# A change to a kernel

A Trainium2 kernel in raw Bass. Each change is traced through the code before it is run; then its result is given, and at the end why.

## The inputs

From the reference program:

~~~python
kernel_name = 'mk_gnn_preln_d2_gnn_r8_91cdb6'
~~~

The reference program's inputs, by name, type and shape:

~~~text
x: float32 [6250, 128]
src: int32 [206250]
dst: int32 [206250]
edge_attr_50: float32 [206250, 50]
edge_type_3: int32 [206250]
node_type_3: int32 [6250]
L0_gnn_emb_table: float32 [3, 128]
L0_gnn_W: float32 [3, 128, 128]
L0_gnn_att_src: float32 [3, 128]
L0_gnn_att_dst: float32 [3, 128]
L0_gnn_bias: float32 [3, 128]
L1_gnn_fW1: float32 [50, 128]
L1_gnn_fb1: float32 [128]
L1_gnn_fW2: float32 [128, 128]
L1_gnn_fb2: float32 [128]
L1_gnn_dW: float32 [128, 128]
L1_gnn_db: float32 [128]
L1_gnn_uW1: float32 [128, 128]
L1_gnn_ub1: float32 [128]
L1_gnn_uW2: float32 [128, 128]
L1_gnn_ub2: float32 [128]
~~~

## The kernel

This version passes the check below. Parts that the changes do not touch are left out, as marked.

~~~python
import numpy as np
import concourse.bass as bass
from concourse import mybir
from contextlib import ExitStack
N, D, NT, RBF = 6250, 128, 3, 50
E = 206250
P = 128
CH = 6
UE = CH * P
SL = 6
NU = -(-E // (UE * SL)) * SL
TURNS = NU // SL
UNITS = -(-E // UE)
REST = UNITS - (TURNS - 1) * SL
REST_CH = -(-(E - (UNITS - 1) * UE) // P)
EP = NU * UE
W = 32
KEYS = NT * W
G = 7
TILES = -(-N // P)
GROUPS = TILES // G
GN = G * P
NP = TILES * P
NW = NP + W
PASSES = NP // W
ROW = D + 1 + NT
TQ = NU // 3
SLOPE = 0.2
EPS = 1e-5
STEP = 2.0 ** 50
assert TILES % G == 0 and TQ <= P and GN // 2 <= 512
fp32, bf16 = mybir.dt.float32, mybir.dt.bfloat16
i32, u16 = mybir.dt.int32, mybir.dt.uint16
ALU, ACT, AX = mybir.AluOpType, mybir.ActivationFunctionType, mybir.AxisListType
def gather(eng, out, table, idx, done):
    eng.indirect_dma_start(out=out, out_offset=None, in_=table[:, :],
                           in_offset=bass.IndirectOffsetOnAxis(ap=idx, axis=0)).then_inc(done, 16)
# ... lines 38 to 51 stand in the diff
        self.ubase = sb("ubase", [P, NU])
        self.base = sb("base", [P, NU])
        self.base_i = sb("base_i", [P, NU], i32)
        self.wide = sb("wide", [P, 1])
        self.narrow = sb("narrow", [P, 1])
        self.passes = sb("passes", [P, 1], i32)
        self.sweep = sb("sweep", [P, 1])
# ... lines 59 to 71 stand in the diff
        body(0, 0, True)
        with eng.Fori(0, (GROUPS - 1) // 2) as i:
            body(2 * i + 1, 1, False)
            body(2 * i + 2, 0, False)
    return run
def prepare(nc, h, a, acc, state, typ, table, project):
    with ExitStack() as ctx:
        sb = lambda name, shape, dt=fp32: ctx.enter_context(nc.sbuf_tensor("pr_" + name, shape, dt))
        pb = lambda name, n=1024: ctx.enter_context(nc.psum_tensor("pr_" + name, [P, n], fp32))
        sem = lambda name: ctx.enter_context(nc.semaphore("pr_" + name))
# ... lines 82 to 85 left out
        score = sb("score", [P, 2 * NT])
        nt_i, nt1h = sb("nt_i", [3, GN], i32), sb("nt1h", [3, GN])
        x, relu, rows, xt = sb("x", [P, 2, G, D]), sb("relu", [P, G, D]), sb("rows", [P, 2, G, ROW]), sb("xt", [P, GN])
# ... lines 89 to 91 left out
        (cst_in, dst_in, typ_in, w_in, att_in, emb_in, nt_in) = (sem(k) for k in "cst_in dst_in typ_in w_in att_in emb_in nt_in".split())
        x_in, out_done, rows_free = ([sem(f"{k}{s}") for s in range(2)] for k in ("x_in", "out_done", "rows_free"))
        (s_lims, s_dst, s_turned, s_cols, s_spread, s_steps, s_weights, s_score, s_const, s_filled, s_onehot, s_emb, s_stats, s_var, s_dev,
         s_inv, s_shift, s_relu, s_feat, s_turn, s_xt, s_scores, s_acc, s_as, s_begun, s_blank) = (sem(k) for k in (
# ... lines 96 to 98 left out
        def _(sp):
            def types(g):
                sp.dma_start(nt_i[:, :], a["node_type_3"][0:1, bass.ds(g * GN, GN)].to_broadcast([3, GN])).then_inc(nt_in, 16)
# ... lines 102 to 104 left out
            sp.dma_start(h.cst[:, :], a["cst"][:, :]).then_inc(cst_in, 16)
# ... lines 106 to 115 left out
            with sp.Fori(0, (GROUPS - 3) // 2) as i:
                for k in range(2):
# ... lines 118 to 121 left out
                    sp.dma_start(x[:, s, :, :], a["x"][bass.ds(g + 2, 1), :, :, :].rearrange("o p t f -> (o p) t f")).then_inc(x_in[s], 16)
# ... lines 123 to 125 left out
        def _(pool):
            pool.sem_inc(rows_free[0], 1)
            pool.sem_inc(rows_free[1], 1)
            for k, (part, value) in enumerate(((state[0:64, :, NP:NW], 0.0), (acc[:, :, NP:NW], 0.0), (state[64:P, :, :], 1.0))):
                if k:
                    pool.wait_ge(s_filled, k)
                pool.memset(part, value).then_inc(s_filled, 1)
            pool.wait_ge(s_filled, 3)
            def store(g, s, count, first):
                if not first:
                    pool.wait_ge(out_done[1 - s], 16 * count)
                    pool.sem_inc(rows_free[1 - s], 1)
                pool.wait_ge(s_feat, g + 1)
                pool.wait_ge(s_as, g + 1)
                pool.dma_start(table[bass.ds(g * GN, GN), :].rearrange("(t p) r -> p t r", p=P), rows[:, s, :, :]).then_inc(out_done[s], 16)
# ... lines 141 to 146 left out
        def _(pe):
# ... lines 148 to 152 left out
            def turn(g, s):
                pe.wait_ge(s_feat, g + 1)
                for t in range(G):
                    last = nc.tensor.transpose(ps_x[:, t * P:(t + 1) * P], rows[:, s, t, 0:D], h.ident)
                last.then_inc(s_turn, 1)
# ... lines 158 to 221 left out
        def _(dve):
# ... lines 223 to 233 left out
            def group(g, s, count, before, first=False):
# ... lines 235 to 239 left out
                nc.vector.tensor_scalar(nt1h[:, :], nt_i[:, :], h.kind[0:3, :], None, ALU.is_equal).then_inc(s_onehot, 1)
                dve.wait_ge(x_in[s], 16 * count + 16)
# ... lines 242 to 245 left out
                dve.sem_inc(s_begun, 1)
# ... lines 247 to 267 left out
            nc.vector.tensor_copy(score[:, :], ps_s[:, 0:2 * NT]).then_inc(s_score, 1)
# ... lines 269 to 285 left out
            nc.vector.tensor_copy(h.ubase[:, :], ps_l[:, 0:NU]).then_inc(s_steps, 1)
            dve.wait_ge(s_steps, 1)
            nc.vector.tensor_tensor(span[:, :], ps_l[:, 512:512 + NU], h.ubase[:, :], ALU.subtract).then_inc(s_steps, 1)
# ... lines 289 to 298 left out
def start_pass(nc, dve, h, r, steps, key_ready, begun, rel, typ=None, less_key=None):
# ... lines 300 to 314 left out
    if typ is None:
        done[0] += 1
        dve.sem_inc(steps, 1)
# ... lines 318 to 323 left out
    dve.sem_inc(begun, 1)
def pass_count(eng, h):
    return eng.value_load(h.passes[0:1, 0:1], min_val=1, max_val=PASSES)
def bases(nc, engine, h, first, count):
    return nc.values_load_multi_w_load_instructions(h.base_i[0:1, bass.ds(first, count)], engines=[engine],
                                                    min_val=0, max_val=N,
                                                    skip_runtime_bounds_check_because="a destination is a node, a padding edge's is N")[1]
def turns(eng, body):
    body(0, True, SL)
# ... lines 333 to 387 stand in the diff
    with ExitStack() as ctx:
        sb = lambda name, shape, dt=fp32: ctx.enter_context(nc.sbuf_tensor("ae_" + name, shape, dt))
        pb = lambda name, n=512: ctx.enter_context(nc.psum_tensor("ae_" + name, [P, n], fp32))
        sem = lambda name: ctx.enter_context(nc.semaphore("ae_" + name))
        idx = [sb(f"idx{v}", [P, LOAD * CH], i32) for v in range(LOADS)]
        xg = sb("xg", [P, XS, CH, ROW])
# ... lines 394 to 403 left out
        rise = sb("rise", [64, 2, KEYS])
        by_key = sb("by_key", [KEYS, D + 1])
        ps_tz, ps_c, ps_k, ps_a = (pb("ps_" + k) for k in "tz c k a".split())
        ps_y = project.ring[:, 0:1024]
        ps_m = [project.ring[:, 1024 + 512 * b:1536 + 512 * b] for b in range(2)]
        ps_z = ps_tz[:, P:P + KEYS]
        HALF = CH // 2 * KEYS
        scores = ps_y[:, :].rearrange("p (h k) -> p h k", h=2)[:, :, 0:HALF]
# ... lines 412 to 417 stand in the diff
         s_less, s_rescale, s_sub, s_e, s_sum, s_by_key, s_back, s_scaled, s_den) = (sem("s_" + k) for k in (
             "oh pick score dst raw masked upper leaky high turned highk z new rise less rescale sub e sum by_key back scaled den").split())
        row_ps, row_out, row_max, merged = (sem(k) for k in "row_ps row_out row_max merged".split())
        den_out = [sem(f"den_out{t}") for t in range(NT)]
        row_banks = (ps_a[:, :], ps_k[:, :]), (ps_y[:, 0:512], ps_y[:, 512:1024]), (ps_m[0], ps_m[1])
        block = ctx.enter_context(nc.Block())
        def kv(ap):
            return ap.rearrange("p (t n) -> p t n", t=NT)
        def den_row(eng, t):
            eng.dma_start(project.den[0:TILES, t, :], state[64:65, t, 0:NP].rearrange("o (j p) -> o j p", p=P)).then_inc(den_out[t], 16)
        @block.sync
# ... lines 429 to 435 stand in the diff
            for t in range(NT):
# ... lines 437 to 443 stand in the diff
            with act.Fori(0, GROUPS) as g:
                for t in range(NT):
                    act.wait_ge(row_ps, g * NT + t + 1)
                    for k in range(2):
                        last = nc.scalar.copy(state[0:64, t, bass.ds(g * GN + k * (GN // 2), GN // 2)], row_banks[t][k][0:64, 0:GN // 2])
                    last.then_inc(row_out, 1)
            with act.Fori(0, pass_count(act, h)) as r:
# ... lines 451 to 455 left out
                def copy_sums(n, fresh):
                    if not fresh:
                        act.wait_ge(s_back, n - 1)
                    act.wait_ge(s_sum, n + XS)
                    nc.scalar.copy(by_key[:, :], ps_k[0:KEYS, 0:D + 1]).then_inc(s_by_key, 1)
                def uppers(n):
                    act.wait_ge(s_masked, n)
                    nc.scalar.activation(upper[:, :].rearrange("p (h k) -> p h k", h=2), scores, ACT.Relu, scale=1.0 - SLOPE).then_inc(s_upper, 1)
# ... lines 464 to 476 left out
                def turn(i, first, count):
                    for s in range(count):
                        n = r * UNITS + i * SL + s + 1
                        lag1, lag2, lag3 = (not (first and s < k) for k in (1, 2, 3))
                        if lag1:
                            uppers(n - 1)
                        elsewhere(s, i * SL + s)
                        if lag3:
                            copy_sums(n - 3, first and s == 3)
                        if lag2:
                            exps(n - 2, s - 2)
                        raw(n, s, first and s == 0)
                        if lag2:
                            rescales(s - 2)
# ... lines 491 to 504 left out
            act.dma_start(h.first_x, a["x"][0, :, :, :]).then_inc(project.first_in, 16)
        @block.tensor
        def _(pe):
            pe.sem_inc(s_sum, XS)
# ... lines 509 to 518 left out
            with pe.Fori(0, pass_count(pe, h)) as r:
                def sums(n, s, chunks, fresh, count=CH):
# ... lines 521 to 526 left out
                    if count - 1 in chunks:
                        last.then_inc(s_sum, 1)
                def back(n, fresh):
# ... lines 530 to 533 left out
                    nc.tensor.matmul(ps_a[64:65, KEYS:2 * KEYS], by_key[:, D:D + 1], h.ident[0:KEYS, 0:KEYS], start=True, stop=True).then_inc(s_back, 1)
                def turned(n):
                    pe.wait_ge(s_high, n)
                    nc.tensor.transpose(ps_tz[0:KEYS, 0:P], high[:, :], h.ident).then_inc(s_turned, 1)
                def targets(n, base, fresh):
                    if not fresh:
                        pe.wait_ge(s_raw, n - 1)
                    nc.tensor.matmul(kv(ps_c[:, 0:KEYS]), h.ones[0:1, :], state[0:1, :, bass.ds(base, W)], start=True, stop=True).then_inc(s_dst, 1)
# ... lines 542 to 549 left out
                def turn(i, first, count):
                    base = bases(nc, mybir.EngineType.PE, h, i * SL, count)
                    for s in range(count):
                        n = r * UNITS + i * SL + s + 1
                        lag1, lag2, lag3 = (not (first and s < k) for k in (1, 2, 3))
                        if lag2:
                            highest_row(n - 2)
                        if lag3:
                            sums(n - 3, s - 3, range(0, CH // 2), first and s == 3)
                        if lag2:
                            maxima(n - 2, s - 2)
                        targets(n, base[s], first and s == 0)
                        if lag3:
                            sums(n - 3, s - 3, range(CH // 2, CH), False)
                            back(n - 3, first and s == 3)
                        if lag1:
                            turned(n - 1)
                pe.wait_ge(key_ready, r + 1)
                pe.sem_inc(begun, 1)
# ... lines 569 to 582 left out
            pe.wait_ge(project.loaded, 48)
            pe.wait_ge(merged, 1)
            project.first(nc, acc, 0, 0)
            project.pair(nc, acc, 0)
            project.pair(nc, acc, 1)
        @block.vector
        def _(dve):
            nc.vector.memset(rise[:, :, :], 0.0).then_inc(rise_zero, 1)
            with dve.Fori(0, pass_count(dve, h)) as r:
                def types(unit):
# ... lines 593 to 600 stand in the diff
                    nc.vector.tensor_reduce(out=sc[:, s % 2, :], in_=pick[:, :, :], op=ALU.add, axis=AX.X).then_inc(s_score, 1)
                def mask(n, s):
                    dve.wait_ge(s_raw, n)
                    nc.vector.scalar_tensor_tensor(out=scores, in0=off[:, s % 2, :, :].rearrange("p (h c) k -> p h (c k)", h=2), scalar=-1.0,
                                                   in1=scores, op0=ALU.mult, op1=ALU.add).then_inc(s_masked, 1)
                def leaky(n, s):
                    dve.wait_ge(s_upper, n)
                    nc.vector.scalar_tensor_tensor(out=by_half[s % 3], in0=scores, scalar=SLOPE, in1=upper[:, :].rearrange("p (h k) -> p h k", h=2),
# ... lines 609 to 612 left out
                def highest_key(n):
                    dve.wait_ge(s_turned, n)
                    nc.vector.tensor_reduce(out=high_k[:, :], in_=ps_tz[0:KEYS, 0:P], op=ALU.max, axis=AX.X).then_inc(s_highk, 1)
                def raise_max(n, base):
# ... lines 617 to 619 left out
                    nc.vector.tensor_tensor(kv(new), kv(ps_z[32:33, 0:KEYS]), m, ALU.max).then_inc(s_new, 1)
# ... lines 621 to 628 left out
                def scale(n, s, base, fresh, final):
# ... lines 630 to 633 left out
                    nc.vector.tensor_tensor(acc[:, :, win], acc[:, :, win], kv(rescale[s % 2]), ALU.mult)
# ... lines 635 to 637 left out
                def add_sums(n, base, final):
                    win = bass.ds(base, W)
                    if final:
                        dve.wait_ge(s_scaled, 2 * r + final)
# ... lines 642 to 654 stand in the diff
                        mask(n - 1, s - 1)
                    if merge:
                        add_sums(n - 4, base(4), max(late - 2, 0))
                    if rescaled:
                        scale(n - 3, s - 3, base(3), fresh and s == 3, late > 1)
                    if chain:
                        leaky(n - 1, s - 1)
                    if weigh:
# ... lines 663 to 683 stand in the diff
            for t in range(1, NT):
                nc.vector.tensor_tensor(project.bias[:, 0, :], project.bias[:, 0, :], project.bias[:, t, :], ALU.add).then_inc(project.summed, 1)
                dve.wait_ge(project.summed, t)
HALVES = ((0, 4), (4, G))
PAIRS = ((0, 1), (2, 3), (4, 5), (6,))
class Project:
# ... lines 690 to 696 stand in the diff
        sp.dma_start(self.w[:, :, :], a["L0_gnn_W"].rearrange("t i o -> i t o")).then_inc(self.loaded, 16)
        sp.dma_start(self.dw[:, :], a["L1_gnn_dW"][:, :]).then_inc(self.loaded, 16)
        sp.dma_start(self.bias[:, :, :], a["L0_gnn_bias"].rearrange("(o t) f -> o t f", o=1).to_broadcast([P, NT, D])).then_inc(self.loaded, 16)
    def part(self, j, t):
# ... lines 701 to 720 left out
class Sources:
    def __init__(self, nc, ctx):
        self.idx = [ctx.enter_context(nc.sbuf_tensor(f"ce_idx{v}", [P, LOAD * CH], i32)) for v in range(LOADS)]
        self.idx_in = [ctx.enter_context(nc.semaphore(f"ce_idx_in{v}")) for v in range(LOADS)]
# ... lines 725 to 728 left out
def finish_attention(nc, h, a, acc, table, y, project, sources):
    with ExitStack() as ctx:
        sb = lambda name, shape, dt=fp32: ctx.enter_context(nc.sbuf_tensor("fa_" + name, shape, dt))
        pb = lambda name: ctx.enter_context(nc.psum_tensor("fa_" + name, [P, 1024], fp32))
        sem = lambda name: ctx.enter_context(nc.semaphore("fa_" + name))
# ... lines 734 to 741 left out
        x_in, stored = ([sem(f"{k}{s}") for s in range(n)] for k, n in (("x_in", GROUPS), ("stored", 2)))
        (s_den, s_inverted, db_in, epsilon, s_bias, s_xb, s_scaled, s_part, s_stats, s_var,
         s_dev, s_inv, s_shift, s_relu, s_y, s_turned, s_ht, s_hd, s_hdc) = (sem(k) for k in (
# ... lines 745 to 747 left out
        def rows(g):
            return x[:, g - 1, :, :] if g else h.first_x
        @block.sync
        def _(sp):
            def load_x(g):
                sp.dma_start(rows(g), a["x"][g, :, :, :]).then_inc(x_in[g], 16)
            def store(g):
                sp.wait_ge(s_hdc, g + 1)
                sp.dma_start(table[g * GN:(g + 1) * GN, :].rearrange("(t p) r -> p t r", p=P), hd[:, g % 2, :, :]).then_inc(stored[g % 2], 16)
            for g in range(1, 4):
                load_x(g)
            sp.dma_start(db[:, :], a["L1_gnn_db"].rearrange("(o f) -> o f", o=1).to_broadcast([P, D])).then_inc(db_in, 16)
# ... lines 760 to 767 left out
        def _(pool):
            def add_bias(g):
                if g:
                    pool.wait_ge(x_in[g], 16)
                else:
                    pool.wait_ge(project.first_in, 16)
# ... lines 774 to 777 left out
            def add_scaled(g):
                for k, (a0, a1) in enumerate(HALVES):
                    pool.wait_ge(s_bias, 2 * g - 1 + k)
                    pool.wait_ge(s_scaled, 2 * g - 1 + k)
                    nc.gpsimd.tensor_tensor(rows(g)[:, a0:a1, :], rows(g)[:, a0:a1, :], scaled[:, g % 2, a0:a1, :], ALU.add).then_inc(s_xb, 1)
            def add_relu(g):
                pool.wait_ge(s_relu, 2 * g + 2)
                nc.gpsimd.tensor_tensor(y[:, g, :, :], rows(g), relu[:, g % 2, :, :], ALU.add).then_inc(s_y, 1)
            pool.wait_ge(project.summed, NT - 1)
# ... lines 787 to 796 left out
        def _(pe):
# ... lines 798 to 807 left out
            def turn(g, k):
                a0, a1 = HALVES[k]
                pe.wait_ge(s_relu, 2 * g + k + 1)
                if g:
                    pe.wait_ge(s_ht, 2 * g - 1 + k)
                for j in range(a0, a1):
                    last = nc.tensor.transpose(ps_h[:, j * P:(j + 1) * P], relu[:, g % 2, j, :], h.ident)
                last.then_inc(s_turned, 1)
            def messages(g):
                for k, (a0, a1) in enumerate(HALVES):
                    pe.wait_ge(s_ht, 2 * g + k + 1)
                    if g:
                        pe.wait_ge(s_hdc, g)
                    else:
                        pe.wait_ge(s_inverted, 2)
                    for j in range(a0, a1):
                        last = nc.tensor.matmul(ps_m[:, j * P:(j + 1) * P], ht[:, j * P:(j + 1) * P], project.dw[:, :], start=True, stop=True)
                    last.then_inc(s_hd, 1)
# ... lines 826 to 848 left out
        def _(act):
            def scale_first(g, k):
                act.wait_ge(project.firsts, 2 * g + k + 1)
# ... lines 852 to 880 left out
        def _(dve):
            def combine(g, run):
                for t in range(1 if g else 0, NT):
                    for k in run:
                        j = g * G + k
                        half = 1 if k < HALVES[0][1] else 2
                        if t == 0:
                            dve.wait_ge(project.firsts, 2 * g + half)
                        if t == 1:
                            dve.wait_ge(project.pairs, project.pair_of(j) + 1)
                        if t == (1 if g else 0):
                            dve.wait_ge(s_xb, 2 * g + half)
# ... lines 893 to 896 left out
            def store_messages(g):
# ... lines 898 to 900 left out
                nc.vector.tensor_tensor(hd[:, g % 2, :, :], ps_m[:, 0:GN].rearrange("p (t f) -> p t f", t=G),
                                        db[:, :].unsqueeze(1).to_broadcast([P, G, D]), ALU.add).then_inc(s_hdc, 1)
            def group(g):
# ... lines 904 to 912 left out
                if g == 0:
                    nc.vector.reciprocal(r[:, :, 2 * G:TILES], ps_den[:, :, 2 * G:TILES]).then_inc(s_inverted, 1)
# ... lines 915 to 934 left out
            for g in range(GROUPS):
                group(g)
            g = GROUPS - 1
# ... lines 938 to 944 stand in the diff
        sem = lambda name: ctx.enter_context(nc.semaphore("ce_" + name))
        H = UE // 2
        fw1, fb1, fw2, fb2 = sb("fw1", [RBF, D]), sb("fb1", [D, 1]), sb("fw2", [D, D]), sb("fb2", [P, D])
        xg = sb("xg", [P, XS, CH, D])
        ea = sb("ea", [RBF, LOADS, LOAD * UE])
        hid = sb("hid", [P, 2, UE])
        msg = sb("msg", [P, 3, CH, D])
        hot = sb("hot", [P, 3, CH, W])
        rel = h.plan
        ps_h = pb("ps_h")
        ps_f = [pb(f"ps_f{b}") for b in range(2)]
        ps_a = [pb(f"ps_a{b}", 512) for b in range(2)]
# ... lines 957 to 962 stand in the diff
        @block.sync
        def _(sp):
            sp.dma_start(fw1[:, :], a["L1_gnn_fW1"][:, :]).then_inc(w_in, 16)
            sp.dma_start(fb1[:, :], a["L1_gnn_fb1"].rearrange("(f o) -> f o", o=1)).then_inc(w_in, 16)
            sp.dma_start(fw2[:, :], a["L1_gnn_fW2"][:, :]).then_inc(w_in, 16)
            sp.dma_start(fb2[:, :], a["L1_gnn_fb2"].rearrange("(o f) -> o f", o=1).to_broadcast([P, D])).then_inc(w_in, 16)
            update.load(sp, a)
            def attributes(r, i, v):
# ... lines 971 to 977 stand in the diff
            with act.Fori(0, pass_count(act, h)) as r:
                def turn(i, first, count):
                    for s in range(count):
                        n, b = r * UNITS + i * SL + s + 1, s % 2
                        act.wait_ge(s_hid, n + XS)
                        if not (first and s < 2):
                            act.wait_ge(s_flt, n - 2)
                        nc.scalar.activation(hid[:, b, :].rearrange("p (k e) -> p k e", k=2), ps_h[:, :].rearrange("p (k e) -> p k e", k=2)[:, :, 0:H],
                                             ACT.Silu, bias=fb1[:, :]).then_inc(s_act, 1)
# ... lines 987 to 993 stand in the diff
            pe.wait_ge(w_in, 64)
            with pe.Fori(0, pass_count(pe, h)) as r:
                def filters(n, s, fresh):
                    b = s % 2
                    pe.wait_ge(s_act, n)
                    if not fresh:
                        pe.wait_ge(s_msg, n - 2 + XS)
# ... lines 1001 to 1003 left out
                def sums(n, s, fresh, count=CH):
                    if not fresh:
                        pe.wait_ge(s_acc, n - 2)
                    pe.wait_ge(s_msg, n + XS)
                    for c in range(count):
                        last = nc.tensor.matmul(ps_a[s % 2][:, 0:W], msg[:, s % 3, c, :], hot[:, s % 3, c, :], start=(c == 0), stop=(c == count - 1))
                    last.then_inc(s_sum, 1)
                def turn(i, first, count):
                    for s in range(count):
                        n = r * UNITS + i * SL + s + 1
                        if not (first and s < 1):
                            pe.wait_ge(s_act, n - 1)
                        if s % LOAD == 0:
                            pe.wait_ge(ea_in[s // LOAD], 16 * (r * TURNS + i + 1))
                        for k in range(2):
                            q = (2 * (s % LOAD) + k) * H
                            last = nc.tensor.matmul(ps_h[:, k * 512:k * 512 + H], fw1[:, :], ea[:, s // LOAD, q:q + H], start=True, stop=True)
                        last.then_inc(s_hid, 1)
                        if not (first and s < 1):
                            filters(n - 1, (s - 1) % SL, first and s < 3)
                        if not (first and s < 3):
                            sums(n - 3, (s - 3) % SL, first and s < 5)
# ... lines 1026 to 1032 left out
        def _(dve):
            dve.sem_inc(s_msg, XS)
            nc.vector.memset(h.sweep[:, :], 0.0).then_inc(cleared, 1)
            nc.vector.memset(acc[:, :], 0.0).then_inc(cleared, 1)
            dve.wait_ge(cleared, 2)
            dve.wait_ge(w_in, 64)
            with dve.Fori(0, pass_count(dve, h)) as r:
                def one_hot(unit, s):
# ... lines 1041 to 1052 stand in the diff
                    if not fresh:
# ... lines 1054 to 1060 stand in the diff
                        n, v = r * UNITS + i * SL + s + 1, (s - 1) % SL
                        if not (first and s < 4):
# ... lines 1063 to 1076 stand in the diff
class Update:
    def __init__(self, nc, ctx):
        sb = lambda name, shape: ctx.enter_context(nc.sbuf_tensor("up_" + name, shape, fp32))
        self.w1, self.b1, self.w2, self.b2 = sb("w1", [D, D]), sb("b1", [D, 1]), sb("w2", [D, D]), sb("b2", [P, D])
        self.loaded = ctx.enter_context(nc.semaphore("up_loaded"))
    def load(self, sp, a):
# ... lines 1083 to 1085 left out
        sp.dma_start(self.b2[:, :], a["L1_gnn_ub2"].rearrange("(o f) -> o f", o=1).to_broadcast([P, D])).then_inc(self.loaded, 16)
def finish(nc, h, acc, update, y, out):
    with ExitStack() as ctx:
        sb = lambda name, shape, dt=fp32: ctx.enter_context(nc.sbuf_tensor("fi_" + name, shape, dt))
        pb = lambda name: ctx.enter_context(nc.psum_tensor("fi_" + name, [P, 1024], fp32))
        sem = lambda name: ctx.enter_context(nc.semaphore("fi_" + name))
        hid = sb("hid", [P, 2, GN])
        ps_u, ps_y = [pb(f"ps_u{s}") for s in range(2)], [pb(f"ps_y{s}") for s in range(2)]
        (out_done, s_u, s_hid, s_v, s_bias, s_y) = (sem(k) for k in "out_done u hid v bias y".split())
        half = GN // 2
        block = ctx.enter_context(nc.Block())
        @block.sync
        def _(sp):
            with sp.Fori(0, GROUPS) as g:
                sp.wait_ge(s_y, g + 1)
                sp.dma_start(out[bass.ds(g * GN, GN), :].rearrange("(t p) f -> p t f", p=P),
                             y[:, bass.ds(g, 1), :, :].rearrange("p o t f -> p (o t) f")).then_inc(out_done, 16)
            sp.wait_ge(out_done, 16 * GROUPS)
        @block.tensor
        def _(pe):
# ... lines 1106 to 1117 left out
            pe.wait_ge(update.loaded, 64)
# ... lines 1119 to 1128 left out
        def _(act):
            act.wait_ge(update.loaded, 64)
            def hidden(g, s, fresh):
# ... lines 1132 to 1134 left out
                nc.scalar.activation(hid[:, s, :].rearrange("p (k n) -> p k n", k=2), ps_u[s][:, :].rearrange("p (k n) -> p k n", k=2)[:, :, 0:half],
                                     ACT.Silu, bias=update.b1[:, :]).then_inc(s_hid, 1)
# ... lines 1137 to 1143 left out
        def _(dve):
            dve.wait_ge(update.loaded, 64)
            def add_bias(g):
                of = y[:, bass.ds(g, 1), :, :].rearrange("p o t f -> p (o t) f")
                nc.vector.tensor_tensor(of, of, update.b2[:, :].unsqueeze(1).to_broadcast([P, G, D]), ALU.add).then_inc(s_bias, 1)
# ... lines 1149 to 1159 left out
def program(nc, a, out):
    table0 = nc.dram_tensor("table0", (NP, ROW), fp32).ap()
    table1 = nc.dram_tensor("table1", (NP, D), fp32).ap()
    with ExitStack() as ctx:
        h = Held(nc, ctx)
        sums = ctx.enter_context(nc.sbuf_tensor("sums", [P, NT, NW], fp32))
        project, sources = Project(nc, ctx), Sources(nc, ctx)
        with ExitStack() as banks:
            with nc.sbuf_tensor("state", [P, NT, NW], fp32) as state, nc.sbuf_tensor("typ", [P, NU, CH], bf16) as typ:
                prepare(nc, h, a, sums, state, typ, table0, project)
                project.ring = banks.enter_context(nc.psum_tensor("ring", [P, 2048], fp32))
                attention_edges(nc, h, a, sums, state, typ, table0, project)
            y = ctx.enter_context(nc.sbuf_tensor("y", [P, GROUPS, G, D], fp32))
# ... lines 1173 to 1179 stand in the diff
    from concourse.bass_utils import run_bass_kernel_spmd
    def padded(v, n, fill):
        return np.concatenate([v, np.full((n - v.shape[0],) + v.shape[1:], fill, v.dtype)])
    def by_unit(v, fill):
        return padded(np.asarray(v), EP, fill).reshape(NU, CH, P).transpose(0, 2, 1)
    given = {k: np.asarray(v) for k, v in inputs.items()}
    arrays = {k: given[k] for k in (
        "L0_gnn_emb_table", "L0_gnn_W", "L0_gnn_bias", "L1_gnn_fW1", "L1_gnn_fb1", "L1_gnn_fW2", "L1_gnn_fb2",
        "L1_gnn_dW", "L1_gnn_db", "L1_gnn_uW1", "L1_gnn_ub1", "L1_gnn_uW2", "L1_gnn_ub2")}
    arrays["cst"] = constants()
    arrays["x"] = padded(given["x"], NP, 0).reshape(GROUPS, G, P, D).transpose(0, 2, 1, 3)
# ... lines 1191 to 1196 stand in the diff
    arrays["edge_attr_50"] = np.pad(attr, ((0, 0), (0, 1), (0, 0)))
    arrays["w_t"] = given["L0_gnn_W"].transpose(2, 0, 1)
    arrays["att"] = np.concatenate([given["L0_gnn_att_src"], given["L0_gnn_att_dst"]]).T
    nc = bacc.Bacc("TRN2", target_bir_lowering=False, num_devices=1)
    arrays = {"in_" + k: np.ascontiguousarray(v) for k, v in arrays.items()}
    a = {k[3:]: nc.dram_tensor(k, v.shape, mybir.dt.from_np(v.dtype), kind="ExternalInput").ap() for k, v in arrays.items()}
    out = nc.dram_tensor("out_x", (NP, D), fp32, kind="ExternalOutput").ap()
# ... lines 1204 to 1206 left out
~~~

## The check

Each version is built for the chip and then run in the instruction-level simulator with its race detector on. The run must end, and the outputs must be finite and agree with the reference within bounds. A version can fail by a data race, a semaphore race, a deadlock, NaN or inf, wrong values, a read of memory that it has not written, or a refusal by the build. The simulator fills memory that was never written with NaN and refuses most reads of bytes that still belong to an earlier tile.

## Change 1, to the kernel above

~~~diff
--- before.py
+++ after.py
@@ -38,14 +38,13 @@
 class Held:
     def __init__(self, nc, ctx):
         sb = lambda name, shape, dt=fp32: ctx.enter_context(nc.sbuf_tensor(name, shape, dt))
-        self.cst = sb("cst", [P, 4 * P + KEYS + 1])
+        self.cst = sb("cst", [P, 3 * P + KEYS + 1])
         c = self.cst
         self.ident = c[:, 0:P]
         self.ones = c[:, P:2 * P]
         self.less_row32 = c[:, 2 * P:3 * P]
-        self.slope = c[:, 3 * P:4 * P]
-        self.iota = c[:, 4 * P:4 * P + KEYS]
-        self.kind = c[:, 4 * P + KEYS:]
+        self.iota = c[:, 3 * P:3 * P + KEYS]
+        self.kind = c[:, 3 * P + KEYS:]
         self.rows_w = sb("rows_w", [P, NT, 64])
         self.dst = sb("dst", [P, NU, CH], u16)
         self.key = sb("key", [P, NU, CH], bf16)
@@ -59,13 +58,12 @@
         self.plan = sb("plan", [P, NU, CH])
         self.first_x = self.plan[:, :, :].rearrange("p u c -> p (u c)")[:, 0:GN].rearrange("p (t f) -> p t f", t=G)
 def constants():
-    c = np.zeros((P, 4 * P + KEYS + 1), np.float32)
+    c = np.zeros((P, 3 * P + KEYS + 1), np.float32)
     c[:, 0:P] = np.eye(P)
     c[:, P:2 * P] = 1
     c[32, 2 * P:3 * P] = -1
-    c[:, 3 * P:4 * P] = SLOPE
-    c[:, 4 * P:4 * P + KEYS] = np.arange(KEYS)
-    c[:, 4 * P + KEYS] = np.arange(P)
+    c[:, 3 * P:3 * P + KEYS] = np.arange(KEYS)
+    c[:, 3 * P + KEYS] = np.arange(P)
     return c
 def node_groups(body):
     def run(eng):
@@ -333,55 +331,127 @@
     with eng.Fori(1, TURNS - 1) as i:
         body(i, False, SL)
     body(TURNS - 1, False, REST)
+TRIPLES = TURNS // 3
+CARRIED = TRIPLES - 1
+CARRY_SLOT = 4
+assert TURNS % 3 == 0 and CARRIED % 2 == 0 and CARRY_SLOT == REST - 1
 def slot(unit):
     return unit % SL
 def chunks_of(i, s):
     return REST_CH if isinstance(i, int) and i == TURNS - 1 and s == REST - 1 else CH
-def landed_by(r, i, s):
-    if s >= REST:
-        return r * 16 * CH * (TURNS - 1) + 16 * CH * (i + 1)
-    short = 16 * (CH - REST_CH) if s == REST - 1 else 0
-    return r * (16 * CH * TURNS - short) + 16 * CH * i + 16 * chunks_of(i, s)
+def landed_by(r, i, s, carried=0, j=0):
+    if s != CARRY_SLOT:
+        return r * 16 * CH * (TURNS - 1 if s >= REST else TURNS) + 16 * CH * (i + 1)
+    gathers = CH * TURNS - (CH - REST_CH) - CARRIED
+    if isinstance(carried, int):
+        return r * 16 * gathers + 16 * CH * i + 16 * (chunks_of(i, s) - carried)
+    return r * 16 * gathers + 16 * (3 * CH - 1) * carried + 16 * CH * j + 16 * CH
+def carry_turns(eng, body):
+    body(0, True, SL, 0)
+    with eng.Fori(1, 3) as i:
+        body(i, False, SL, 0)
+    with eng.Fori(1, CARRIED) as t, eng.Fori(0, 3) as j:
+        body(3 * t + j, False, SL, t, j)
+    with eng.Fori(3 * CARRIED, TURNS - 1) as i:
+        body(i, False, SL, CARRIED)
+    body(TURNS - 1, False, REST, CARRIED)
 LOAD = 3
 LOADS = SL // LOAD
 def first_indices(sp, a, idx, idx_in):
     for v in range(LOADS):
         sp.dma_start(idx[v][:, :], a["src"][v, :, 0:P // 2, :]).then_inc(idx_in[v], 16)
-def load_indices(sp, a, h, idx, idx_in, gathered, landed, ahead=lambda r, i, v: None):
+class Carry:
+    def __init__(self, sb, sem, width, project):
+        self.width = width
+        self.stage = sb("stage", [P, 2, width])
+        self.lists = project.row_lists
+        self.rows_in, self.list_in, self.carried = sem("rows_in"), sem("list_in"), sem("carried")
+        self.turn = project.carry_turn
+    def landed(self, eng, r, s, carried):
+        if s == CARRY_SLOT and not (isinstance(carried, int) and carried == 0):
+            eng.wait_ge(self.carried, 16 * (r * CARRIED + carried))
+    def read_list(self, sp, a, chunk, b):
+        sp.dma_start(self.lists[:, b, :], a["src_rows"][bass.ds(chunk - 1, 1), :]).then_inc(self.list_in, 16)
+    def collect(self, nc, sp, table, b, q):
+        todo = range(q * P // (3 * LOADS), (q + 1) * P // (3 * LOADS))
+        for first in range(todo[0], todo[-1] + 1, 8):
+            part = range(first, min(first + 8, todo[-1] + 1))
+            rows = nc.values_load_multi_w_load_instructions(
+                self.lists[:, b, part[0]:part[-1] + 1], engines=[mybir.EngineType.SP], min_val=0, max_val=N - 1,
+                skip_runtime_bounds_check_because="a source is a node")[1]
+            for p, row in zip(part, rows):
+                sp.dma_start(self.stage[p:p + 1, b, :], table[bass.ds(row, 1), :]).then_inc(self.rows_in, 16)
+def load_indices(nc, sp, a, h, idx, idx_in, gathered, landed, carry, table, xg, xg_free, ahead=lambda r, i, v: None):
     def read(r, i, v, count=SL):
         s = min(v * LOAD + LOAD, count) - 1
-        sp.wait_ge(gathered[s], landed_by(r, i, s))
+        sp.wait_ge(gathered[s], landed_by(r, i, s, CARRIED))
+    def following(r, i, v):
+        read(r, i, v)
+        sp.dma_start(idx[v][:, :],
+                     a["src"][bass.ds((i + 1) * LOADS + v, 1), :, 0:P // 2, :].rearrange("u o p c -> (u o) p c")).then_inc(idx_in[v], 16)
+        ahead(r, i + 1, v)
+    def deliver(r, t, b):
+        sp.wait_ge(carry.rows_in, 16 * P * (r * CARRIED + t))
+        sp.sem_inc(carry.turn, 1)
+        sp.wait_ge(xg_free, r * UNITS + 3 * t * SL + CARRY_SLOT + 1)
+        sp.dma_start(xg[:, CARRY_SLOT, CH - 1, 0:carry.width], carry.stage[:, b, :]).then_inc(carry.carried, 16)
+    def triple(r, t, b, first=False):
+        for q in range(3 * LOADS):
+            j, v = divmod(q, LOADS)
+            following(r, 3 * t + j, v)
+            if q == 0:
+                if not first:
+                    deliver(r, t, b)
+                sp.wait_ge(carry.list_in, 16 * (r * CARRIED + t + 1))
+                carry.read_list(sp, a, t + 2, b)
+                if not first:
+                    sp.wait_ge(carry.carried, 16 * (r * CARRIED + t))
+                    sp.sem_inc(carry.turn, 1)
+            carry.collect(nc, sp, table, 1 - b, q)
+    carry.read_list(sp, a, 1, 1)
     passes = pass_count(sp, h)
     with sp.Fori(0, passes) as r:
-        def following(i):
-            for v in range(LOADS):
-                read(r, i, v)
-                sp.dma_start(idx[v][:, :],
-                             a["src"][bass.ds((i + 1) * LOADS + v, 1), :, 0:P // 2, :].rearrange("u o p c -> (u o) p c")).then_inc(idx_in[v], 16)
-                ahead(r, i + 1, v)
         for v in range(LOADS):
             ahead(r, 0, v)
-        following(0)
-        with sp.Fori(1, TURNS - 1) as i:
-            following(i)
+        triple(r, 0, 0, True)
+        with sp.Fori(0, CARRIED // 2 - 1) as p:
+            triple(r, 2 * p + 1, 1)
+            triple(r, 2 * p + 2, 0)
+        triple(r, CARRIED - 1, 1)
+        for q in range(2 * LOADS):
+            j, v = divmod(q, LOADS)
+            following(r, 3 * CARRIED + j, v)
+            if q == 0:
+                deliver(r, CARRIED, 0)
         for v in range(LOADS):
             read(r, TURNS - 1, v, REST)
             sp.dma_start(idx[v][:, :], a["src"][v, :, 0:P // 2, :]).then_inc(idx_in[v], 16)
     for v in range(LOADS):
         sp.wait_ge(idx_in[v], 16 * (passes * TURNS + 1))
+    sp.wait_ge(carry.list_in, 16 * (passes * CARRIED + 1))
     sp.sem_inc(landed, 1)
-def gather_units(pool, h, table, xg, width, idx, idx_in, gathered, xg_free, pool_turn):
+def gather_units(pool, h, table, xg, width, idx, idx_in, gathered, xg_free, pool_turn, carry):
     with pool.Fori(0, pass_count(pool, h)) as r:
-        def turn(i, first, count):
+        def turn(i, first, count, carried=None):
             for s in range(count):
                 if s % LOAD == 0:
                     pool.wait_ge(idx_in[s // LOAD], 16 * (r * TURNS + i + 1))
                 pool.wait_ge(xg_free, r * UNITS + (XS if first else i * SL + s + 1))
                 pool.sem_inc(pool_turn, 1)
-                for c in range(chunks_of(i, s)):
+                taken = carried is not None and s == CARRY_SLOT
+                for c in range(CH - 1 if taken else chunks_of(i, s)):
                     k = s % LOAD * CH + c
                     gather(pool, xg[:, s, c, 0:width], table, idx[s // LOAD][:, k:k + 1], gathered[s])
-        turns(pool, turn)
+        turn(0, True, SL)
+        with pool.Fori(1, 3) as i:
+            turn(i, False, SL)
+        with pool.Fori(1, TRIPLES - 1) as t:
+            turn(3 * t, False, SL, t)
+            with pool.Fori(1, 3) as j:
+                turn(3 * t + j, False, SL)
+        turn(3 * CARRIED, False, SL, CARRIED)
+        turn(3 * CARRIED + 1, False, SL)
+        turn(TURNS - 1, False, REST)
 XS = 6
 assert XS == SL
 def attention_edges(nc, h, a, acc, state, typ, table, project):
@@ -412,6 +482,7 @@
         less_max, rescale = ([ps_m[b][:, k * KEYS:(k + 1) * KEYS] for b in range(2)] for k in range(2))
         idx_in = [sem(f"idx_in{v}") for v in range(LOADS)]
         gathered = [sem(f"gathered{s}") for s in range(XS)]
+        carry = Carry(sb, sem, ROW, project)
         landed, pool_turn, steps, key_ready, begun, rise_zero = (
             sem(k) for k in "landed pool_turn steps key_ready begun rise_zero".split())
         (s_oh, s_pick, s_score, s_dst, s_raw, s_masked, s_upper, s_leaky, s_high, s_turned, s_highk, s_z, s_new, s_rise,
@@ -429,7 +500,7 @@
         def _(sp):
             first_indices(sp, a, idx, idx_in)
             project.load(sp, a)
-            load_indices(sp, a, h, idx, idx_in, gathered, landed)
+            load_indices(nc, sp, a, h, idx, idx_in, gathered, landed, carry, table, xg, s_sum)
             sp.wait_ge(merged, 1)
             den_row(sp, 0)
             den_row(sp, 2)
@@ -437,7 +508,7 @@
                 sp.wait_ge(den_out[t], 16)
         @block.gpsimd
         def _(pool):
-            gather_units(pool, h, table, xg, ROW, idx, idx_in, gathered, s_sum, pool_turn)
+            gather_units(pool, h, table, xg, ROW, idx, idx_in, gathered, s_sum, pool_turn, carry)
         @block.scalar
         def _(act):
             act.sem_inc(row_out, NT)
@@ -593,8 +664,9 @@
                     of = typ[:, bass.ds(unit, 1), :].rearrange("p o c -> p (o c)")
                     nc.vector.tensor_tensor(oh3[:, :, :], of.unsqueeze(2).to_broadcast([P, CH, NT]),
                                             h.iota[:, 0:NT].unsqueeze(1).to_broadcast([P, CH, NT]), ALU.is_equal).then_inc(s_oh, 1)
-                def score(n, s, i):
-                    dve.wait_ge(gathered[s], landed_by(r, i, s))
+                def score(n, s, i, carried, j):
+                    carry.landed(dve, r, s, carried)
+                    dve.wait_ge(gathered[s], landed_by(r, i, s, carried, j))
                     dve.wait_ge(s_oh, n)
                     nc.vector.tensor_tensor(pick[:, :, :], oh3[:, :, :], xg[:, s % XS, :, D + 1:ROW], ALU.mult).then_inc(s_pick, 1)
                     dve.wait_ge(s_pick, n)
@@ -642,13 +714,13 @@
                     dve.wait_ge(s_back, n)
                     nc.vector.tensor_tensor(acc[:, :, win], acc[:, :, win], kv(ps_a[:, 0:KEYS]), ALU.add)
                     nc.vector.tensor_tensor(state[64:65, :, win], state[64:65, :, win], kv(ps_a[64:65, KEYS:2 * KEYS]), ALU.add).then_inc(s_den, 1)
-                def step(n, s, i, unit, base, stages, fresh, late=0):
+                def step(n, s, i, unit, base, stages, fresh, carried=None, j=0, late=0):
                     look, chain, weigh, rescaled, merge = (k in stages for k in range(5))
                     if weigh:
                         highest_key(n - 2)
                     if look:
                         types(unit)
-                        score(n, s, i)
+                        score(n, s, i, carried, j)
                     if weigh:
                         raise_max(n - 2, base(2))
                     if chain:
@@ -663,21 +735,21 @@
                         subtract(n - 2, s - 2)
                     if chain:
                         highest(n - 1, s - 1)
-                def turn(i, first, count):
+                def turn(i, first, count, carried, j=0):
                     back = 0 if first else 4
                     base = bases(nc, mybir.EngineType.DVE, h, i * SL - back, count - 2 + back)
                     for s in range(count):
                         step(r * UNITS + i * SL + s + 1, s, i, i * SL + s, lambda k: base[s + back - k],
-                             [k for k in range(5) if not first or k <= s], first)
+                             [k for k in range(5) if not first or k <= s], first, carried, j)
                 start_pass(nc, dve, h, r, steps, key_ready, begun, rel, typ, less_key[:, :, :])
                 with dve.If(r < 1), dve.Fori(0, GROUPS) as g:
                     dve.wait_ge(row_out, NT * g + 2 * NT)
                     own = state[32:33, :, bass.ds(g * GN, GN)]
                     nc.vector.scalar_tensor_tensor(out=own, in0=own, scalar=SLOPE, in1=own, op0=ALU.mult, op1=ALU.max).then_inc(row_max, 1)
-                turns(dve, turn)
+                carry_turns(dve, turn)
                 base = bases(nc, mybir.EngineType.DVE, h, UNITS - 4, 4)
                 for q in range(4):
-                    step((r + 1) * UNITS + q + 1, slot(UNITS) + q, None, None, lambda k: base[q + 4 - k], range(q + 1, 5), False, q + 1)
+                    step((r + 1) * UNITS + q + 1, slot(UNITS) + q, None, None, lambda k: base[q + 4 - k], range(q + 1, 5), False, late=q + 1)
                 dve.wait_ge(s_den, (r + 1) * UNITS)
             dve.sem_inc(merged, 1)
             dve.wait_ge(project.loaded, 48)
@@ -690,7 +762,10 @@
     def __init__(self, nc, ctx):
         sb = lambda name, shape: ctx.enter_context(nc.sbuf_tensor("pj_" + name, shape, fp32))
         self.w, self.dw, self.bias = sb("w", [P, NT, D]), sb("dw", [P, D]), sb("bias", [P, NT, D])
-        self.den = sb("den", [TILES, NT, P])
+        shared = sb("den", [P, NT, P])
+        self.den = shared[0:TILES, :, :]
+        self.carry_turn = ctx.enter_context(nc.semaphore("pj_carry_turn"))
+        self.row_lists = shared[64:65, 0:2, :].bitcast(i32)
         self.loaded, self.summed, self.first_in, self.firsts, self.pairs = (
             ctx.enter_context(nc.semaphore("pj_" + k)) for k in "loaded summed first_in firsts pairs".split())
     def load(self, sp, a):
@@ -938,7 +1013,7 @@
             dve.wait_ge(s_relu, 2 * g + 2)
             nc.vector.tensor_tensor(y[:, g, :, :], rows(g), relu[:, g % 2, :, :], ALU.add)
             store_messages(g)
-def convolution_edges(nc, h, a, acc, update, table, sources):
+def convolution_edges(nc, h, a, acc, update, table, sources, project):
     with ExitStack() as ctx:
         sb = lambda name, shape, dt=fp32: ctx.enter_context(nc.sbuf_tensor("ce_" + name, shape, dt))
         pb = lambda name, n=1024: ctx.enter_context(nc.psum_tensor("ce_" + name, [P, n], fp32))
@@ -957,6 +1032,7 @@
         sem_landed = sem("landed")
         gathered = [sem(f"gathered{s}") for s in range(XS)]
         ea_in = [sem(f"ea_in{v}") for v in range(LOADS)]
+        carry = Carry(sb, lambda name: sem("c_" + name), D, project)
         (w_in, pool_turn, steps, key_ready, begun, cleared, s_hid, s_act, s_flt, s_bias, s_msg, s_sum, s_acc) = (
             sem("c_" + k) for k in "w_in pool_turn steps key_ready begun cleared hid act flt bias msg sum acc".split())
         block = ctx.enter_context(nc.Block())
@@ -971,7 +1047,7 @@
                 sp.wait_ge(s_hid, r * UNITS + (XS if isinstance(i, int) and i == 0 else (i - 1) * SL + LOAD * (v + 1) + XS))
                 sp.dma_start(ea[:, v, :],
                              a["edge_attr_50"][:, 0:10, bass.ds((i * LOADS + v) * LOAD * UE, LOAD * UE)]).then_inc(ea_in[v], 16)
-            load_indices(sp, a, h, sources.idx, sources.idx_in, gathered, sem_landed, attributes)
+            load_indices(nc, sp, a, h, sources.idx, sources.idx_in, gathered, sem_landed, carry, table, xg, s_msg, attributes)
         @block.scalar
         def _(act):
             act.wait_ge(w_in, 64)
@@ -987,7 +1063,7 @@
                 turns(act, turn)
         @block.gpsimd
         def _(pool):
-            gather_units(pool, h, table, xg, D, sources.idx, sources.idx_in, gathered, s_msg, pool_turn)
+            gather_units(pool, h, table, xg, D, sources.idx, sources.idx_in, gathered, s_msg, pool_turn, carry)
         @block.tensor
         def _(pe):
             pe.sem_inc(s_hid, XS)
@@ -1041,12 +1117,13 @@
                     keys = h.key[:, bass.ds(unit, 1), :].rearrange("p o c -> p (o c)")
                     nc.vector.tensor_tensor(hot[:, s % 3, :, :], h.iota[:, 0:W].unsqueeze(1).to_broadcast([P, CH, W]),
                                             keys.unsqueeze(2).to_broadcast([P, CH, W]), ALU.is_equal)
-                def messages(n, s, i):
+                def messages(n, s, i, carried, j=0):
                     filt = ps_f[s % 2][:, 0:CH * D].rearrange("p (c f) -> p c f", c=CH)
                     dve.wait_ge(s_flt, n)
                     nc.vector.tensor_tensor(filt, filt, fb2[:, :].unsqueeze(1).to_broadcast([P, CH, D]), ALU.add).then_inc(s_bias, 1)
                     dve.wait_ge(s_bias, n)
-                    dve.wait_ge(gathered[s], landed_by(r, i, s))
+                    carry.landed(dve, r, s, carried)
+                    dve.wait_ge(gathered[s], landed_by(r, i, s, carried, j))
                     nc.vector.tensor_tensor(msg[:, s % 3, :, :], filt, xg[:, s % XS, :, :], ALU.mult).then_inc(s_msg, 1)
                 def merge(n, s, base, fresh):
                     dve.wait_ge(s_sum, n)
@@ -1054,7 +1131,7 @@
                         dve.wait_ge(s_acc, n - 1)
                     win = bass.ds(base, W)
                     nc.vector.tensor_tensor(acc[:, win], acc[:, win], ps_a[s % 2][:, 0:W], ALU.add).then_inc(s_acc, 1)
-                def turn(i, first, count):
+                def turn(i, first, count, carried, j=0):
                     back = 0 if first else 4
                     base = bases(nc, mybir.EngineType.DVE, h, i * SL - back, count - 4 + back)
                     for s in range(count):
@@ -1063,14 +1140,14 @@
                             merge(n - 4, (s - 4) % SL, base[s + back - 4], first and s == 4)
                         if not (first and s < 1):
                             one_hot(i * SL + s - 1, v)
-                            messages(n - 1, v, i if s else i - 1)
+                            messages(n - 1, v, i if s else i - 1, carried, j)
                 start_pass(nc, dve, h, r, steps, key_ready, begun, rel[:, :, :])
-                turns(dve, turn)
+                carry_turns(dve, turn)
                 n = (r + 1) * UNITS
                 base = bases(nc, mybir.EngineType.DVE, h, UNITS - 4, 4)
                 merge(n - 3, slot(UNITS - 4), base[0], False)
                 one_hot(UNITS - 1, slot(UNITS - 1))
-                messages(n, slot(UNITS - 1), TURNS - 1)
+                messages(n, slot(UNITS - 1), TURNS - 1, CARRIED)
                 for k in range(1, 4):
                     merge(n - 3 + k, slot(UNITS - 4 + k), base[k], False)
                 dve.wait_ge(s_acc, n)
@@ -1173,7 +1250,7 @@
             finish_attention(nc, h, a, sums, table1, y, project, sources)
         update = Update(nc, ctx)
         messages = sums[:, 0, :]
-        convolution_edges(nc, h, a, messages, update, table1, sources)
+        convolution_edges(nc, h, a, messages, update, table1, sources, project)
         finish(nc, h, messages, update, y, out)
 def kernel(**inputs):
     import concourse.bacc as bacc
@@ -1191,6 +1268,8 @@
     arrays["node_type_3"] = padded(given["node_type_3"], NP, 0).reshape(1, NP)
     src = by_unit(given["src"], 0).reshape(NU // LOAD, LOAD, P, CH).transpose(0, 2, 1, 3)
     arrays["src"] = np.pad(src.reshape(NU // LOAD, 2, P // 2, LOAD * CH), ((0, 0), (0, 0), (0, 1), (0, 0)))
+    carried = (3 * SL * np.arange(1, TRIPLES) + CARRY_SLOT) * CH + CH - 1
+    arrays["src_rows"] = padded(given["src"], EP, 0).reshape(NU * CH, P)[np.append(carried, carried[0])]
     arrays["dst"] = by_unit(given["dst"], N).transpose(1, 0, 2)
     arrays["edge_type_3"] = by_unit(given["edge_type_3"], 0).transpose(1, 0, 2)
     attr = padded(given["edge_attr_50"], EP, 0).T.reshape(RBF // 10, 10, EP)
~~~

### Trace

1. The hunks in order.
   - `cst` loses `slope` (128 columns), in `Held` and `constants()`.
   - `landed_by` is rewritten, and `carry_turns` is new (DVE loops).
   - `Carry` is new: `stage` [P,2,width], semaphores `rows_in`, `list_in`, `carried`, and `lists` from `project.row_lists`.
   - `load_indices` (SP) becomes triples. `gather_units` (Pool) drops one gather in slot 4 of every third turn.
   - The attention block gets a carry, and `score`, `step` and `turn` take `carried, j`.
   - `den` grows to P partitions, and `row_lists` is its partition 64.
   - The convolution block gets its own carry, and `messages` takes `carried, j`.
   - The host adds `src_rows`.

2. Constants: UE=768, NU=270, TURNS=45, UNITS=269. REST=269-264=5. REST_CH covers 206250-205824=426 edges, so 4 chunks. TRIPLES=15, CARRIED=14, CARRY_SLOT=4=REST-1. All asserts hold.

3. Constant columns. `iota` and `kind` shift by P in both the views and `constants()`: width 3*128+96+1=481, and `kind` is the last column. The printed uses of the slope are the immediate `SLOPE`. No printed line reads `h.slope`; the left-out lines cannot be checked.

4. Pool count in slot 4. Turns 0..2 issue 6 each (18). Each t=1..13 issues 5+6+6=17. Turn 42 issues 5, turn 43 issues 6, turn 44 issues 4. Total 18+221+15=254. `gathers` is 270-2-14=254. Do the waits agree?
   - Turn 0: 96.
   - Turn 3 (t=1, j=0): 16*17+96=368=16*23.
   - Turn 4: 464=16*29.
   - Turn 6 (t=2): 544+96=640=16*40.
   - Turn 42: 16*252+16*(6-14)=3904=16*244.
   - Turn 44: 4224+16*(4-14)=4064=16*254.

   Every value matches. The other slots keep their counts: slot 5 has 44 turns per pass, the rest 45.

5. SP's `read` passes `CARRIED` for every turn. Could that give slot 4 a wrong target? s is 2 or 5 in `following`, neither of which uses it. Only the last `read(r, 44, 1, REST)` has s=4, and there 14 is right: 4064.

6. Which rows arrive? `src_rows` holds chunk (18k+4)*6+5 for k=1..14, then k=1 again. That is unit 18k+4, turn 3k slot 4, chunk 5, exactly the gather Pool omits. `by_unit` cuts units as (CH, P), so edge p of the chunk belongs on partition p, and `stage[p:p+1, b, :]` puts it there. Parts of `collect` are 0,21,42,64,85,106,128: all 128 rows once, each part split into groups of at most 8 rows.

7. List buffers. The initial read puts chunk 1 in `lists[1]`. Triple 0 (b=0) waits 16, reads chunk 2 into buffer 0 and collects from 1 into `stage[1]`. Triple 1 (b=1) delivers `stage[1]`, waits 32, reads chunk 3 into buffer 1 and collects from 0. Triple 13 (b=1) reads chunk 15, the repeated first one, into buffer 1, where the next pass's triple 0 looks. `list_in` then is 16*15, and the next wait is 16*(14+0+1). The overwritten list was consumed by SP register loads whose values already formed the DMA addresses. Each wait comes before the next read is issued, so no later increment can meet it. The final wait is 16*(14*passes+1).

8. Rows. `deliver(t)` waits `rows_in` for 16*128*(14r+t). Triples 0..t-1 issued exactly 128t rows, and the collection for t+1 begins only after `deliver`. The Trainium skill's DMA page says a shared semaphore can be filled by a later DMA and that only the full count proves landing; here the target is the sum of all issued increments, so every row must have landed. This closes both the stage RAW and a counting race.

9. Stage reuse. Can `collect` in triple t overwrite a buffer still being delivered? `stage[1-b]` was last read by `deliver(t-1)`, and `sp.wait_ge(carry.carried, 16 * (r * CARRIED + t))` stands before the collection. Triple 0 of pass 1 writes `stage[1]`, last read by `deliver(13)`, which triple 13 waited for. Triple 1 writes `stage[0]`, read by `deliver(14)` of the old pass, covered by its wait of 16*(14r+1).

10. The new write `xg[:, 4, 5, 0:width]` is by SP while Pool writes chunks 0..4 of that slot. SP waits `xg_free` for r*269+18t+5. Pool's own wait for i=3t, s=4 is the same number. With the start value 6 this means unit n-6 has been consumed by PE in attention, or by DVE in convolution. The readers: `score` waits `carried` through `carry.landed` and then `gathered[4]`; `messages` does the same. At s=5 `messages` takes v=4 with the present `i`, `carried` and `j`. At s=0 it takes v=5, where `carried` is ignored. The convolution tail uses (44, CARRIED). PE's `sums` is three units behind `score` in attention; its own wait line is left out, but the softmax chain it consumes begins at `score`.

11. Overwriting a delivered chunk: turn 43's ordinary gather into slot 4 chunk 5 waits for consumption of turn 42, which DVE reached only after `carried`. The next pass's turn 0 waits r*269+6, all earlier units. Can `deliver(t+1)` increment while DVE waits for t in turn 3t+2? It needs that very unit consumed, so the wait is already past.

12. Deadlock. At triple t SP does `following(3t, 0)` (gathers up to slot 2), then waits for consumption of unit n=18t-1. In attention PE does `sums(18t-1)` at n=18t+2, slot 1, whose indices were loaded in turn 3t-1. Convolution's `ahead` waits for `s_hid` of n=18t+3; PE before that needs only messages up to 18t-1. Neither needs slot 4 of turn 3t. Rows need only the table and lists. The last section does `following(42,0)`, `deliver(14)`, then three more through i=43: list index 89 of 90. The loop gives triples 1..12, then 13. No cycle.

13. `den` and lists. `project.den` is partitions 0..48, the lists partition 64, so `den_row` never touches them. The per-partition size of `den` is unchanged. The list's bytes are written by DMA before any load. The second block's first read comes after the first block's final `list_in` wait. `carry_turn` is incremented only by SP and no printed line waits on it.

14. Late `step` calls now pass `late=q+1` by keyword, and look is absent, so `carried=None` is never used. The tail semantics stand.

15. Space. Attention adds 2*132*4=1056 bytes and `cst` gives back 512, net 544. The two large tensors take 151296 bytes, and many `ae_` tensors are left out, so the total cannot be formed; some risk remains. Convolution has no `state` (75648 bytes less) and adds 1024.

16. Weighing. Counts, buffers, indices and order all close. The riskiest access is the SP write to `xg` chunk 5, closed by the `xg_free` wait and DVE's `carried` wait. What remains is the unseen space total and builder limits on the row loads. The forecast is a pass.

Verdict before the run: it passes the check (chance of passing: 77 in 100).

### Result

The version passed the check. It also gave the right result on a Trainium2 chip.

## Why change 1 passed

A near version deadlocked:

~~~text
DeadlockException: Deadlock detected!
simulate(): machine quiescent with 10 timeline(s) still parked — deadlock:
  Core 0: SP waits for an instruction of its own.
  The program has branches, so an instruction said to be still to come may never run.
  Core 0: SP is stuck at I-1686 (EventSemaphore, just before kernel.py:377): ae_list_in0 (Sem156) is 16 and must be >= 32. SP I-2691 (DMACopy, kernel.py:372) would add 16, but comes 297 instructions after this wait, on the same engine; 1 more instruction would add to it.
[cut]
~~~

From that version to this one (the hunks that bear on the fault; 15 others are left out):

~~~diff
--- before.py
+++ after.py
@@ -364,11 +366,11 @@
         self.stage = sb("stage", [P, 2, width])
         self.lists = project.row_lists
-        self.rows_in, self.list_in = ([sem(f"{k}{b}") for b in range(2)] for k in ("rows_in", "list_in"))
-        self.carried, self.turn = sem("carried"), sem("carry_turn")
+        self.rows_in, self.list_in, self.carried = sem("rows_in"), sem("list_in"), sem("carried")
+        self.turn = project.carry_turn
     def landed(self, eng, r, s, carried):
         if s == CARRY_SLOT and not (isinstance(carried, int) and carried == 0):
             eng.wait_ge(self.carried, 16 * (r * CARRIED + carried))
-    def read_list(self, sp, a, number, b):
-        sp.dma_start(self.lists[:, b, :], a["src_rows"][bass.ds(number, 1), :]).then_inc(self.list_in[b], 16)
+    def read_list(self, sp, a, chunk, b):
+        sp.dma_start(self.lists[:, b, :], a["src_rows"][bass.ds(chunk - 1, 1), :]).then_inc(self.list_in, 16)
     def collect(self, nc, sp, table, b, q):
         todo = range(q * P // (3 * LOADS), (q + 1) * P // (3 * LOADS))
@@ -389,10 +391,10 @@
                      a["src"][bass.ds((i + 1) * LOADS + v, 1), :, 0:P // 2, :].rearrange("u o p c -> (u o) p c")).then_inc(idx_in[v], 16)
         ahead(r, i + 1, v)
-    def deliver(r, t, b, uses):
-        sp.wait_ge(carry.rows_in[b], 16 * P * uses)
+    def deliver(r, t, b):
+        sp.wait_ge(carry.rows_in, 16 * P * (r * CARRIED + t))
         sp.sem_inc(carry.turn, 1)
         sp.wait_ge(xg_free, r * UNITS + 3 * t * SL + CARRY_SLOT + 1)
         sp.dma_start(xg[:, CARRY_SLOT, CH - 1, 0:carry.width], carry.stage[:, b, :]).then_inc(carry.carried, 16)
-    def triple(r, t, b, uses, first=False):
+    def triple(r, t, b, first=False):
         for q in range(3 * LOADS):
             j, v = divmod(q, LOADS)
@@ -400,29 +402,26 @@
             if q == 0:
                 if not first:
-                    deliver(r, t, b, uses)
-                    carry.read_list(sp, a, t + 1, b)
-                sp.wait_ge(carry.carried, 16 * (r * CARRIED + t))
-                sp.sem_inc(carry.turn, 1)
-                sp.wait_ge(carry.list_in[1 - b], 16 * (uses + b))
-                sp.sem_inc(carry.turn, 1)
+                    deliver(r, t, b)
+                sp.wait_ge(carry.list_in, 16 * (r * CARRIED + t + 1))
+                carry.read_list(sp, a, t + 2, b)
+                if not first:
+                    sp.wait_ge(carry.carried, 16 * (r * CARRIED + t))
+                    sp.sem_inc(carry.turn, 1)
             carry.collect(nc, sp, table, 1 - b, q)
-    for b in (1, 0):
-        carry.read_list(sp, a, 1 - b, b)
+    carry.read_list(sp, a, 1, 1)
     passes = pass_count(sp, h)
     with sp.Fori(0, passes) as r:
-        half = r * (CARRIED // 2)
         for v in range(LOADS):
             ahead(r, 0, v)
-        triple(r, 0, 0, half + 1, True)
+        triple(r, 0, 0, True)
         with sp.Fori(0, CARRIED // 2 - 1) as p:
-            triple(r, 2 * p + 1, 1, half + p + 1)
-            triple(r, 2 * p + 2, 0, half + p + 1)
-        triple(r, CARRIED - 1, 1, half + CARRIED // 2)
+            triple(r, 2 * p + 1, 1)
+            triple(r, 2 * p + 2, 0)
+        triple(r, CARRIED - 1, 1)
         for q in range(2 * LOADS):
             j, v = divmod(q, LOADS)
             following(r, 3 * CARRIED + j, v)
             if q == 0:
-                deliver(r, CARRIED, 0, half + CARRIED // 2)
-                carry.read_list(sp, a, CARRIED + 1, 0)
+                deliver(r, CARRIED, 0)
         for v in range(LOADS):
             read(r, TURNS - 1, v, REST)
~~~

The easiest place to break was SP's hand-off of row lists. SP both issues each list DMA and waits for it, so a target above what it has already issued can never be met.

The near version kept one semaphore per buffer and waited with `sp.wait_ge(carry.list_in[1 - b], 16 * (uses + b))`. Buffer 0 got one list before the loop (16). In triple 1, b=1 and uses=1, so the target is 32. The next read into buffer 0 is issued only in triple 2. The message says this: `ae_list_in0 (Sem156) is 16 and must be >= 32`, with DMACopy I-2691 297 instructions later on SP.

The passing version counts all lists on one semaphore and waits `16 * (r * CARRIED + t + 1)` before `carry.read_list(sp, a, t + 2, b)`. By then one initial read plus t reads in this pass, and CARRIED per earlier pass, have been issued, exactly the target: 16 at triple 0, 32 at triple 1, 16*14 at triple 13, 16*15 at triple 0 of pass 1. The wait precedes the next read, so it also proves that every earlier list has landed.

The deciding rule, that an engine cannot pass a wait whose increment it issues later, comes from the message and the code. The Trainium skill's DMA page supports waiting for the full count. The chip result was correct too.

The trace in hindsight. Step 7 decided it: it ran `list_in` through triples 0, 1 and 13 and the pass boundary, and placed each wait before the next read. Steps 8, 9 and 12 did the same for `rows_in`, `carried` and SP's progress.

Recounted: 254 gathers in slot 4, targets 23, 29, 40, 244 and 254 times 16, list index 89 of 90.

Step 3 rested on left-out uses of `h.slope`, step 10 on PE's left-out wait in `sums`, and step 15 on a space total that cannot be formed. The build and the run settle steps 3 and 15 and show no race for step 10. The open doubt in step 16, builder limits on the row loads, is settled as well.

To carry over. When one engine both issues DMAs and waits on their semaphore, as in this double-buffered list prefetch, count for the first trips of each buffer how many increments stand before each wait in program order, and require the target to equal that count.
